# Length-masked state-space convolution, then gated MLP with per-sequence low-rank adapters

A Trainium2 kernel in raw Bass, and a series of changes to it. Each change is traced through the code, then its result is given.

The first phase builds a convolution kernel per head on the vector, scalar and tensor engines, stores it to DRAM, reloads it as Toeplitz tiles and convolves on the tensor engine; the masked result plus the residual replaces `xt`. The second phase runs `SW` = 4 sweeps of `UNITS` = 72 weight units, loaded by the sync engine into `NSLOT` = 3 slots of `raw`. The scalar engine copies each unit to `whi` in `split_hi`, the vector engine subtracts into `wlo` in `split_lo`, and `passes` multiplies high and low parts in three matmuls. Counting semaphores order all of it: `s_raw`, `s_whi`, `s_wlo` and `s_unit` carry a unit from load to release, while `s_ev`, `s_xlo`, `s_xres`, `s_xst` and `s_out` order activations, residual loads and output stores. The pool engine gathers the adapters that `idx` selects into DRAM and saves the first phase's result to `x1_d`.

## The inputs

The reference program's inputs, by name, type and shape:

~~~text
x: float32 [32, 64, 1024]
itok_B_8_3872: int32 [32]
itok_B_2_6: int32 [32]
L0_cond_log_dt: float32 [64]
L0_cond_C: float32 [64, 64, 2]
L0_cond_log_A_real: float32 [64, 64]
L0_cond_A_imag: float32 [64, 64]
L0_cond_D: float32 [64]
L1_cond_W_gate: float32 [2752, 1024]
L1_cond_W_up: float32 [2752, 1024]
L1_cond_W_down: float32 [1024, 2752]
L1_cond_A_gate: float32 [1, 16, 16, 1024]
L1_cond_B_gate: float32 [1, 16, 2752, 16]
L1_cond_A_up: float32 [1, 16, 16, 1024]
L1_cond_B_up: float32 [1, 16, 2752, 16]
L1_cond_A_down: float32 [1, 16, 16, 2752]
L1_cond_B_down: float32 [1, 16, 1024, 16]
~~~

## The kernel

This version passes the check below.

~~~python
from contextlib import ExitStack
import numpy as np
import concourse.bass as bass
from concourse import mybir
F32 = mybir.dt.float32
F32R = mybir.dt.float32r
I32 = mybir.dt.int32
ALU = mybir.AluOpType
ACT = mybir.ActivationFunctionType
P = 128
B, H, L = 32, 64, 1024
F = 2752
R, RANK = 16, 16
C = L // P
G = 8
BG = B // G
SW = 4
T = B * H // SW
HB = H * BG
FT = F // P
FR = F - FT * P
KT = FT + 1
NS = 64
NA = 32
KPAD = P + L
HG = 8
NG = H // HG
NTT = 4
NCV = 4
GU0 = 3
TD0 = GU0 + 2 * FT
DN0 = TD0 + 3
UNITS = DN0 + 3 * C
NSLOT = 3
UW = 10
assert UNITS % NSLOT == 0 and GU0 % NSLOT == 0 and (2 * FT) % 6 == 0
GUT = C + 1
TDT = (8, 8, 6)
DNT = (8, 8, 7)
EV_TG, EV_TU, EV_L, EV_GU, EV_TD, EV_Y = 0, 1, 2, 3, 3 + FT, 5 + FT
EVS = EV_Y + C
HIS = 4 + FT
SIL = 2 + FT
GATHERS = 17
ACS = 1 + FT
CA, CB, CPOS, CMASK, CPH, CAL, CBE, CNAL = 0, 32, 64, 72, 80, 81, 82, 83
NC_ = 84
MAGIC = 12582912.0
TWO_PI = 6.283185307179586
PI_A = 6.28125
PI_B = 1014 / 2 ** 19
PI_C = TWO_PI - PI_A - PI_B
LN_A = 0.693359375
LN_B = 0.6931471805599453 - LN_A
SIN_SCALE = float(np.nextafter(np.float32(TWO_PI), np.float32(0)))
def build(nc, xt_d, xn_d, idx_d, len_d, par_d, cst_d, wgu_d, wl_d, bgu_d, wd_d, wdl_d, bd_d,
          ag_d, au_d, ad_d, out_d):
    k_d = nc.dram_tensor("k_pad", [H, KPAD], F32, kind="Internal")
    x1_d = nc.dram_tensor("x1_keep", [P, G, C, HB], F32, kind="Internal").ap()
    bgs_d = nc.dram_tensor("bgu_sel", [SW, FT + 1, P, 2 * P], F32, kind="Internal").ap()
    bds_d = nc.dram_tensor("bd_sel", [SW, C, P, 2, P], F32, kind="Internal").ap()
    ags_d = nc.dram_tensor("a_gate_sel", [SW, P, C * P], F32, kind="Internal").ap()
    aus_d = nc.dram_tensor("a_up_sel", [SW, P, C * P], F32, kind="Internal").ap()
    ads_d = nc.dram_tensor("a_down_sel", [SW, P, KT * P], F32, kind="Internal").ap()
    k_ap = k_d.ap()
    with ExitStack() as ctx:
        START = (nc.sbuf_base + 31) // 32 * 32
        ARENA = 206 * 1024
        ctx.enter_context(nc.sbuf_tensor("arena", [P, ARENA], mybir.dt.uint8))
        class Region:
            def __init__(self, start):
                self.at = start
            def take(self, name, shape, dt=F32):
                t = nc.alloc_sbuf_tensor_at(name, [P, *shape], dt, offset=self.at)
                self.at += (int(np.prod(shape)) * 4 + 31) // 32 * 32
                assert self.at <= START + ARENA, (name, self.at)
                return t
        common = Region(START)
        raw = common.take("raw", [NSLOT, UW * P])
        whi = common.take("whi", [NSLOT, UW * P], F32R)
        wlo = common.take("wlo", [NSLOT, UW * P], F32R)
        cst = common.take("cst", [NC_])
        idx = common.take("idx", [2 * B], I32)
        a = Region(common.at)
        xt = a.take("xt", [G, C, H, BG])
        tt = a.take("tt", [NTT, L])
        xn = a.take("xn", [2, NTT, C * B])
        split_at = a.at
        par = a.take("par", [6, H])
        leni = a.take("leni", [B], I32)
        lenf = a.take("lenf", [B])
        mask = a.take("mask", [C, B])
        ctmp = a.take("ctmp", [2, C * B])
        zero = a.take("zero", [P])
        sm = {n: a.take("sm_" + n, [2 * H if n in ("z", "ek", "er", "ep", "es") else H]) for n in (
            "z", "ek", "er", "ep", "es", "dre", "dim", "r", "rc", "v", "kk", "cs", "sn", "ed", "er1", "ei",
            "nr", "ni", "u1", "u2", "u3", "u4", "ar", "den", "c1", "c2")}
        eki = a.take("eki", [2 * H], I32)
        tb = {n: a.take("tb_" + n, [HG, NA]) for n in (
            "p", "k", "f", "g", "fc", "f2", "g2", "f3", "q1", "q2", "m1", "m2", "s1", "co1", "s2", "t1", "t2",
            "gg", "e2")}
        ksb = a.take("ksb", [HG, NA])
        a_all = a.take("a_all", [KT, R * RANK])
        a_sel = a.take("a_sel", [KT * P])
        b = Region(common.at)
        acthi = b.take("acthi", [KT, T], F32R)
        actlo = b.take("actlo", [KT, T], F32R)
        b.at = max(b.at, split_at)
        xhi = b.take("xhi", [C, T], F32R)
        xlo = b.take("xlo", [C, T], F32R)
        tghi = b.take("tghi", [2, T], F32R)
        tglo = b.take("tglo", [2, T], F32R)
        sg = b.take("sg", [3, T])
        upc = b.take("upc", [T])
        atmp = b.take("atmp", [3, T])
        xstage = b.take("xstage", [2, T])
        xres = b.take("xres", [2, T])
        ostage = b.take("ostage", [2, T])
        ps = [ctx.enter_context(nc.psum_tensor(f"ps{i}", [P, 512], F32)) for i in range(8)]
        def sem(name):
            return ctx.enter_context(nc.semaphore(name))
        s_in = sem("s_in")
        s_idx = sem("s_idx")
        s_xt = sem("s_xt")
        s_xn = [sem(f"s_xn{i}") for i in range(2)]
        s_zero = sem("s_zero")
        s_zst = sem("s_zst")
        s_chain = sem("s_chain")
        s_small = sem("s_small")
        s_smallA = sem("s_smallA")
        s_arg = sem("s_arg")
        s_trig = sem("s_trig")
        s_tab = sem("s_tab")
        s_kmm = sem("s_kmm")
        s_ksb = sem("s_ksb")
        s_kst = sem("s_kst")
        s_tt = [sem(f"s_tt{i}") for i in range(NTT)]
        s_conv = sem("s_conv")
        s_cev = sem("s_cev")
        s_x1 = sem("s_x1")
        s_x1st = sem("s_x1st")
        s_bg = sem("s_bg")
        s_al = sem("s_al")
        s_acp = sem("s_acp")
        s_ast = sem("s_ast")
        s_raw = [sem(f"s_raw{i}") for i in range(NSLOT)]
        s_whi = sem("s_whi")
        s_wlo = sem("s_wlo")
        s_unit = sem("s_unit")
        s_ev = sem("s_ev")
        s_hi = sem("s_hi")
        s_sil = sem("s_sil")
        s_t = sem("s_t")
        s_act = sem("s_act")
        s_xhi = sem("s_xhi")
        s_xlo = sem("s_xlo")
        s_xst = [sem(f"s_xst{i}") for i in range(2)]
        s_xres = [sem(f"s_xres{i}") for i in range(2)]
        s_out = [sem(f"s_out{i}") for i in range(2)]
        block = ctx.enter_context(nc.Block())
        @block.sync
        def _(sp):
            sp.dma_start(idx[0:1, 0:B], idx_d).then_inc(s_idx, 16)
            sp.dma_start(cst[:, :], cst_d).then_inc(s_in, 16)
            sp.dma_start(par[:, :, :], par_d).then_inc(s_in, 16)
            sp.dma_start(leni[:, :], bass.AP(tensor=len_d.tensor, offset=0, ap=[[0, P], [1, B]])).then_inc(s_in, 16)
            for g in range(0, G, 2):
                sp.dma_start(xt[:, g:g + 2], xt_d[:, g:g + 2]).then_inc(s_xt, 16)
            sp.wait_ge(s_zero, 1)
            sp.dma_start(k_ap[:, 0:P], zero[0:H, :]).then_inc(s_zst, 16)
            sp.wait_ge(s_zst, 16)
            def toeplitz(h, slot):
                src = bass.AP(tensor=k_d, offset=h * KPAD + 1, ap=[[1, P], [1, L]])
                sp.dma_start(tt[:, slot, :], src).then_inc(s_tt[slot], 16)
            def residual(q, slot):
                sp.dma_start(xn[:, slot, :, :], xn_d[q]).then_inc(s_xn[slot], 16)
            sp.wait_ge(s_kst, 16)
            for h in range(HG):
                if h >= NTT:
                    sp.wait_ge(s_conv, h - NTT + 1)
                toeplitz(h, h % NTT)
                if h % NTT == 0:
                    residual(h // NTT, h // NTT)
            with sp.Fori(1, NG) as g:
                sp.wait_ge(s_kst, 16 * (g + 1))
                for i in range(HG):
                    sp.wait_ge(s_conv, HG * g + i - NTT + 1)
                    toeplitz(HG * g + i, i % NTT)
                    if i % NTT == 0:
                        sp.wait_ge(s_x1, HG * g + i - NTT)
                        residual(2 * g + i // NTT, i // NTT)
            def load(j, m, first, second, n0):
                slot = m % NSLOT
                if n0 is not None:
                    sp.wait_ge(s_wlo, n0 - NSLOT + 1)
                for dst, src in (first, second):
                    sp.dma_start(raw[:, slot, dst[0] * P:dst[1] * P], src).then_inc(s_raw[slot], 16)
            def head_units(j, n0):
                sp.wait_ge(s_bg, 16 * GATHERS * (j + 1))
                for m, src in ((0, ags_d), (1, aus_d)):
                    load(j, m, ((0, 4), src[j, :, 0:4 * P]), ((4, 8), src[j, :, 4 * P:8 * P]),
                         None if n0 is None else n0 + m)
                load(j, 2, ((0, 8), wl_d), ((8, 10), bgs_d[j, FT]), None if n0 is None else n0 + 2)
            def body_units(j):
                n0 = UNITS * j
                with sp.Fori(0, FT // 3) as t:
                    for q in range(6):
                        half = q % 2
                        load(j, GU0 + q,
                             ((0, 8), wgu_d[3 * t + q // 2, :, half * C * P:(half + 1) * C * P]),
                             ((8, 9), bgs_d[j, 3 * t + q // 2, :, half * P:(half + 1) * P]),
                             n0 + GU0 + 6 * t + q)
                k0 = 0
                for u, k in enumerate(TDT):
                    load(j, TD0 + u, ((0, 4), ads_d[j, :, k0 * P:(k0 + 4) * P]),
                         ((4, k), ads_d[j, :, (k0 + 4) * P:(k0 + k) * P]), n0 + TD0 + u)
                    k0 += k
                with sp.Fori(0, C) as c:
                    for u in range(3):
                        n = n0 + DN0 + 3 * c + u
                        if u < 2:
                            load(j, DN0 + u, ((0, 4), wd_d[c, :, u * 8 * P:(u * 8 + 4) * P]),
                                 ((4, 8), wd_d[c, :, (u * 8 + 4) * P:(u + 1) * 8 * P]), n)
                        else:
                            load(j, DN0 + u, ((0, 5), wd_d[c, :, 16 * P:21 * P]),
                                 ((5, 7), bds_d[j, c].rearrange("p g n -> p (g n)")), n)
            sp.wait_ge(s_ast, 16 * 3 * SW)
            head_units(0, None)
            with sp.Fori(0, SW - 1) as j:
                body_units(j)
                head_units(j + 1, UNITS * (j + 1))
            body_units(SW - 1)
        @block.gpsimd
        def _(pool):
            pool.memset(zero[:, :], 0.0).then_inc(s_zero, 1)
            pool.wait_ge(s_idx, 16)
            pool.wait_ge(s_xt, 16 * 4)
            def gather_b(j):
                pool.dma_start(bds_d[j, :, 0:FR, :, :], wdl_d).then_inc(s_bg, 16)
                for b8 in range(8):
                    r = pool.value_load(idx[0:1, bass.ds(8 * j + b8, 1)], min_val=0, max_val=R - 1)
                    pool.dma_start(bgs_d[j, :, b8 * RANK:(b8 + 1) * RANK, :], bgu_d[r]).then_inc(s_bg, 16)
                    p0 = FR + (b8 % BG) * RANK
                    pool.dma_start(bds_d[j, :, p0:p0 + RANK, b8 // BG, :], bd_d[r]).then_inc(s_bg, 16)
            gather_b(0)
            for m, (src, dst, kt) in enumerate(((ag_d, ags_d, C), (au_d, aus_d, C), (ad_d, ads_d, KT))):
                if m:
                    pool.wait_ge(s_ast, 16 * SW * m)
                pool.dma_start(a_all[:, 0:kt, :], src).then_inc(s_al, 16)
                pool.wait_ge(s_al, 16 * (m + 1))
                with pool.Fori(0, SW) as j:
                    pool.wait_ge(s_ast, 16 * (SW * m + j))
                    sel = a_sel[:, 0:kt * P].rearrange("p (k n) -> p k n", n=P)
                    for b8 in range(8):
                        r = pool.value_load(idx[0:1, bass.ds(8 * j + b8, 1)], min_val=0, max_val=R - 1)
                        pool.tensor_copy(sel[:, :, b8 * RANK:(b8 + 1) * RANK],
                                         a_all[:, 0:kt, bass.ds(r * RANK, RANK)]).then_inc(s_acp, 1)
                    pool.wait_ge(s_acp, 8 * (SW * m + j + 1))
                    pool.wait_ge(s_al, 16 * (m + 1))
                    pool.dma_start(dst[j], a_sel[:, 0:kt * P]).then_inc(s_ast, 16)
            pool.wait_ge(s_ast, 16 * 3 * SW)
            pool.wait_ge(s_x1, H)
            for j in range(SW):
                pool.dma_start(x1_d[:, 2 * j:2 * j + 2],
                               xt[:, 2 * j:2 * j + 2].rearrange("p g c h b -> p g c (h b)")).then_inc(s_x1st, 16)
            with pool.Fori(1, SW) as j:
                pool.wait_ge(s_bg, 16 * GATHERS * j)
                pool.wait_ge(s_x1st, 16 * SW)
                gather_b(j)
        @block.tensor
        def _(pe):
            def k_group(g):
                pe.wait_ge(s_tab, g + 1)
                for i in range(HG):
                    last = nc.tensor.matmul(ps[7][0:NA, i * NA:(i + 1) * NA], tb["gg"][:, i, :], tb["e2"][:, i, :],
                                            start=True, stop=True)
                last.then_inc(s_kmm, 1)
            def conv(h, slot, wait, first=False):
                pe.wait_ge(s_tt[slot], wait)
                if not first:
                    pe.wait_ge(s_cev, h - NCV + 1)
                for d in range(C):
                    mov = xt[:, :, 0:C - d, h, :].rearrange("p g c b -> p c g b")
                    last = nc.tensor.matmul(ps[slot][:, d * B:C * B], tt[:, slot, d * P:(d + 1) * P], mov,
                                            start=(d == 0), stop=(d == C - 1), skip_group_check=True)
                last.then_inc(s_conv, 1)
            k_group(0)
            k_group(1)
            pe.wait_ge(s_xt, 16 * 4)
            for h in range(NTT):
                conv(h, h, 16, first=True)
            for h in range(NTT, HG):
                conv(h, h % NTT, 32)
            k_group(2)
            with pe.Fori(1, NG - 2) as g:
                for i in range(HG):
                    conv(HG * g + i, i % NTT, 16 * (2 * g + i // NTT + 1))
                k_group(g + 2)
            for g in (NG - 2, NG - 1):
                for i in range(HG):
                    conv(HG * g + i, i % NTT, 16 * (2 * g + i // NTT + 1))
            def passes(out, slot, k, hi, lo, start, stop, rows=P):
                w_hi = whi[0:rows, slot, k * P:(k + 1) * P]
                w_lo = wlo[0:rows, slot, k * P:(k + 1) * P]
                nc.tensor.matmul(out, w_hi, hi, start=start, stop=False, skip_group_check=True)
                nc.tensor.matmul(out, w_hi, lo, start=False, stop=False, skip_group_check=True)
                return nc.tensor.matmul(out, w_lo, hi, start=False, stop=stop, skip_group_check=True)
            def x_tiles(bank, slot, stop):
                for k in range(C):
                    last = passes(ps[bank][:, :], slot, k, xhi[:, k, :], xlo[:, k, :], k == 0, stop and k == C - 1)
                return last
            def sweep(j):
                n0 = UNITS * j
                for m in range(2):
                    pe.wait_ge(s_wlo, n0 + m + 1)
                    for k in range(C):
                        if m == 0:
                            pe.wait_ge(s_xlo, C * j + k + 1)
                        last = passes(ps[m][:, :], m, k, xhi[:, k, :], xlo[:, k, :], k == 0, k == C - 1)
                    last.then_inc(s_unit, 1)
                pe.wait_ge(s_wlo, n0 + 3)
                x_tiles(2, 2, False)
                pe.wait_ge(s_t, 3 * j + 2)
                passes(ps[2][:, :], 2, 8, tghi[:, 0, :], tglo[:, 0, :], False, False)
                passes(ps[2][:, :], 2, 9, tghi[:, 1, :], tglo[:, 1, :], False, True).then_inc(s_unit, 1)
                with pe.Fori(0, FT // 3) as t:
                    for q in range(6):
                        bank, slot = (GU0 + q) % 6, q % NSLOT
                        pe.wait_ge(s_wlo, n0 + GU0 + 6 * t + q + 1)
                        if q % 2 == 0:
                            pe.wait_ge(s_ev, EVS * j + 3 * t + q // 2 + 1)
                        x_tiles(bank, slot, False)
                        passes(ps[bank][:, :], slot, C, tghi[:, q % 2, :], tglo[:, q % 2, :],
                               False, True).then_inc(s_unit, 1)
                k0 = 0
                for u, kt in enumerate(TDT):
                    pe.wait_ge(s_wlo, n0 + TD0 + u + 1)
                    pe.wait_ge(s_act, ACS * j + min(k0 + kt + 1, ACS))
                    for k in range(kt):
                        kk, rows = k0 + k, P if k0 + k < FT else FR
                        last = passes(ps[6][:, :], u, k, acthi[0:rows, kk, :], actlo[0:rows, kk, :],
                                      kk == 0, kk == FT, rows)
                    last.then_inc(s_unit, 1)
                    k0 += kt
                def output(c, bank):
                    for u, kt in enumerate(DNT):
                        pe.wait_ge(s_wlo, n0 + DN0 + 3 * c + u + 1)
                        if u == 0:
                            pe.wait_ge(s_ev, EVS * j + EV_Y + c - 1)
                        for k in range(min(kt, FT - 8 * u)):
                            last = passes(ps[bank][:, :], u, k, acthi[:, 8 * u + k, :], actlo[:, 8 * u + k, :],
                                          u + k == 0, False)
                        if u == 2:
                            pe.wait_ge(s_t, 3 * j + 3)
                            for g in range(2):
                                cols = slice(g * HB, (g + 1) * HB)
                                last = passes(ps[bank][:, cols], u, 5 + g, acthi[:, FT, cols], actlo[:, FT, cols],
                                              False, True)
                        last.then_inc(s_unit, 1)
                with pe.Fori(0, C // 2) as c2:
                    output(2 * c2, 7)
                    output(2 * c2 + 1, 6)
            with pe.Fori(0, SW) as j:
                sweep(j)
        @block.scalar
        def _(act):
            act.wait_ge(s_small, 1)
            nc.scalar.activation(sm["sn"][:, :], sm["r"][:, :], ACT.Sin, scale=SIN_SCALE).then_inc(s_smallA, 1)
            nc.scalar.activation(sm["cs"][:, :], sm["rc"][:, :], ACT.Sin, scale=SIN_SCALE).then_inc(s_smallA, 1)
            def tables(g):
                act.wait_ge(s_arg, g + 1)
                nc.scalar.activation(tb["m1"][:], tb["q1"][:], ACT.Exp).then_inc(s_trig, 1)
                nc.scalar.activation(tb["m2"][:], tb["q2"][:], ACT.Exp).then_inc(s_trig, 1)
                nc.scalar.activation(tb["s1"][:], tb["f"][:], ACT.Sin, scale=SIN_SCALE).then_inc(s_trig, 1)
                nc.scalar.activation(tb["co1"][:], tb["fc"][:], ACT.Sin, scale=SIN_SCALE).then_inc(s_trig, 1)
                nc.scalar.activation(tb["s2"][:], tb["f3"][:], ACT.Sin, scale=SIN_SCALE).then_inc(s_trig, 1)
                act.wait_ge(s_ksb, g + 1)
                dst = k_ap[bass.ds(HG * g, HG), P:KPAD].rearrange("h (a b) -> a h b", b=NA)
                act.dma_start(dst, ksb[0:NA, :, :]).then_inc(s_kst, 16)
                act.wait_ge(s_kst, 16 * (g + 1))
            with act.Fori(0, NG) as g:
                tables(g)
            def split_hi(unit, m, cols, first=False):
                loads, n = unit
                slot = m % NSLOT
                act.wait_ge(s_raw[slot], loads)
                if not first:
                    act.wait_ge(s_unit, n - NSLOT + 1)
                nc.scalar.activation(whi[:, slot, 0:cols * P], raw[:, slot, 0:cols * P], ACT.Copy).then_inc(s_whi, 1)
            def unit(j, m, t=0):
                return (UNITS // NSLOT * 32 * j + 32 * (m // NSLOT + 1) + 64 * t, UNITS * j + m + 6 * t)
            def t_hi(j, e):
                act.wait_ge(s_ev, EVS * j + e + 1)
                nc.scalar.activation(tghi[:, e, :], atmp[:, e, :], ACT.Copy).then_inc(s_hi, 1)
            def act_hi(j, ev, k, slot, rows=P):
                act.wait_ge(s_ev, ev + 1)
                nc.scalar.activation(acthi[0:rows, bass.ds(k, 1), :].rearrange("p a n -> p (a n)"),
                                     atmp[0:rows, slot, :], ACT.Copy).then_inc(s_hi, 1)
            def x_hi(c, src):
                nc.scalar.activation(xhi[:, c, :], src, ACT.Copy).then_inc(s_xhi, 1)
            def x1_chunk(j, c):
                return x1_d[:, bass.ds(2 * j, 2), c, :]
            def by_group(tile):
                return tile.rearrange("p (g n) -> p g n", g=2)
            def residual_in(j, c):
                act.wait_ge(s_ev, EVS * j + (EV_Y + c - 1 if c >= 2 else 0))
                act.dma_start(by_group(xres[:, c % 2, :]), x1_chunk(j, c)).then_inc(s_xres[c % 2], 16)
            def next_x_in(j, c):
                act.wait_ge(s_xlo, C * (j + 1) + max(c - 1, 0))
                act.dma_start(by_group(xstage[:, c % 2, :]), x1_chunk(j + 1, c)).then_inc(s_xst[c % 2], 16)
            def store(j, c):
                act.wait_ge(s_ev, EVS * j + EV_Y + c + 1)
                act.dma_start(out_d[:, bass.ds(2 * j, 2), c, :],
                              by_group(ostage[:, c % 2, :])).then_inc(s_out[c % 2], 16)
            def steps_gu(j, t, look):
                for q in range(6):
                    m = GU0 + 1 + q
                    look(m + 2, t)
                    act.wait_ge(s_unit, UNITS * j + m + 6 * t)
                    i3, bank = q // 2, (GU0 + q) % 6
                    if q % 2 == 0:
                        nc.scalar.activation(sg[:, i3, :], ps[bank][:, :], ACT.Silu).then_inc(s_sil, 1)
                    else:
                        act_hi(j, EVS * j + EV_GU + 3 * t + i3, 3 * t + i3, i3)
            def sweep(j, last):
                def look(m, t=0):
                    if m < UNITS:
                        cols = (GUT if m < TD0 else TDT[m - TD0] if m < DN0 else DNT[(m - DN0) % 3])
                        cols = UW if m == 2 else C if m < 2 else cols
                        split_hi(unit(j, m, t), m, cols)
                    elif not last:
                        split_hi(unit(j + 1, m - UNITS), m, C)
                look(2)
                act.wait_ge(s_unit, UNITS * j + 1)
                look(3)
                t_hi(j, 0)
                look(4)
                t_hi(j, 1)
                look(5)
                act.wait_ge(s_unit, UNITS * j + 3)
                nc.scalar.activation(sg[0:FR, 2, :], ps[2][0:FR, :], ACT.Silu).then_inc(s_sil, 1)
                nc.scalar.activation(upc[0:FR, :], ps[2][FR:P, :], ACT.Copy).then_inc(s_sil, 1)
                act.wait_ge(s_x1st, 16 * SW)
                act_hi(j, EVS * j + EV_L, FT, 2, FR)
                with act.Fori(0, FT // 3 - 1) as t:
                    steps_gu(j, t, look)
                steps_gu(j, FT // 3 - 1, lambda m, t: look(m + 6 * t))
                for m in (46, 47, 48):
                    look(m + 2)
                act.wait_ge(s_ev, EVS * j + EV_TD + 2)
                nc.scalar.activation(acthi[FR:P, FT, :], atmp[FR:P, 0, :], ACT.Copy).then_inc(s_hi, 1)
                for c in range(2):
                    residual_in(j, c)
                    if not last:
                        next_x_in(j, c)
                for c in range(C):
                    look(DN0 + 3 * c + 3)
                    if c:
                        store(j, c - 1)
                    if c and c + 1 < C:
                        residual_in(j, c + 1)
                        if not last:
                            next_x_in(j, c + 1)
                    if not last:
                        act.wait_ge(s_xst[c % 2], 16 * (C // 2) * j + 16 * (c // 2 + 1))
                        x_hi(c, xstage[:, c % 2, :])
                    for m in range(DN0 + 3 * c + 4, min(DN0 + 3 * c + 6, UNITS + 2)):
                        look(m)
                store(j, C - 1)
            act.wait_ge(s_x1, H)
            act.wait_ge(s_ast, 16 * 3 * SW)
            for c in range(C):
                x_hi(c, xt[:, 0:2, c, :, :].rearrange("p g h b -> p g (h b)"))
                if c < 2:
                    split_hi(unit(0, c), c, C, first=True)
            with act.Fori(0, SW - 1) as j:
                sweep(j, False)
            sweep(SW - 1, True)
            for i in range(2):
                act.wait_ge(s_out[i], 16 * SW * C // 2)
        @block.vector
        def _(dve):
            V = nc.vector
            count = [0]
            def link(ins):
                count[0] += 1
                ins.then_inc(s_chain, 1)
                dve.wait_ge(s_chain, count[0])
            dve.wait_ge(s_in, 16 * 3)
            def exp(dst, z, n):
                k, r, p, s = (sm[x][:, 0:n] for x in ("ek", "er", "ep", "es"))
                link(V.tensor_scalar(p, z, 88.0, -87.0, ALU.min, ALU.max))
                link(V.tensor_scalar(k, p, 1.4426950408889634, MAGIC, ALU.mult, ALU.add))
                link(V.tensor_scalar(k, k, MAGIC, None, ALU.subtract))
                link(V.scalar_tensor_tensor(r, k, -LN_A, p, ALU.mult, ALU.add))
                link(V.scalar_tensor_tensor(r, k, -LN_B, r, ALU.mult, ALU.add))
                link(V.tensor_scalar(p, r, 1.0 / 5040, 1.0 / 720, ALU.mult, ALU.add))
                for f in (120, 24, 6, 2, 1):
                    link(V.tensor_tensor(p, p, r, ALU.mult))
                    link(V.tensor_scalar(p, p, 1.0 / f, None, ALU.add))
                link(V.tensor_tensor(p, p, r, ALU.mult))
                link(V.tensor_scalar(p, p, 1.0, None, ALU.add))
                link(V.tensor_scalar(s, k, 127.0, None, ALU.add))
                link(V.tensor_copy(eki[:, 0:n], s))
                link(V.tensor_scalar(eki[:, 0:n], eki[:, 0:n], 23, None, ALU.logical_shift_left))
                link(V.tensor_tensor(dst, p, eki[:, 0:n].bitcast(F32), ALU.mult))
            dt, are = sm["z"][:, 0:H], sm["z"][:, H:2 * H]
            exp(sm["z"][:, :], par[:, 0:2, :].rearrange("p a h -> p (a h)"), 2 * H)
            link(V.tensor_scalar(sm["ar"][:], are, -1.0, None, ALU.mult))
            link(V.tensor_tensor(sm["dre"][:], sm["ar"][:], dt, ALU.mult))
            link(V.tensor_tensor(sm["dim"][:], par[:, 2, :], dt, ALU.mult))
            kk, v, r, rc = (sm[x][:] for x in ("kk", "v", "r", "rc"))
            link(V.tensor_scalar(kk, sm["dim"][:], 1.0 / TWO_PI, MAGIC, ALU.mult, ALU.add))
            link(V.tensor_scalar(kk, kk, MAGIC, None, ALU.subtract))
            link(V.scalar_tensor_tensor(v, kk, -PI_A, sm["dim"][:], ALU.mult, ALU.add))
            link(V.scalar_tensor_tensor(v, kk, -PI_B, v, ALU.mult, ALU.add))
            link(V.scalar_tensor_tensor(v, kk, -PI_C, v, ALU.mult, ALU.add))
            link(V.tensor_scalar(v, v, 1.0 / TWO_PI, None, ALU.mult))
            link(V.tensor_scalar(kk, v, MAGIC, MAGIC, ALU.add, ALU.subtract))
            link(V.tensor_tensor(r, v, kk, ALU.subtract))
            link(V.tensor_scalar(v, r, 0.25, None, ALU.add))
            link(V.tensor_scalar(kk, v, MAGIC, MAGIC, ALU.add, ALU.subtract))
            V.tensor_tensor(rc, v, kk, ALU.subtract).then_inc(s_small, 1)
            exp(sm["ed"][:], sm["dre"][:], H)
            dve.wait_ge(s_smallA, 2)
            cr, ci = par[:, 3, :], par[:, 4, :]
            s = {n: sm[n][:] for n in sm}
            link(V.tensor_tensor(s["er1"], s["ed"], s["cs"], ALU.mult))
            link(V.tensor_scalar(s["er1"], s["er1"], 1.0, None, ALU.subtract))
            link(V.tensor_tensor(s["ei"], s["ed"], s["sn"], ALU.mult))
            def product(dr, di, ar_, ai_, br, bi, op_r, op_i):
                link(V.tensor_tensor(s["u1"], ar_, br, ALU.mult))
                link(V.tensor_tensor(s["u2"], ai_, bi, ALU.mult))
                link(V.tensor_tensor(dr, s["u1"], s["u2"], op_r))
                link(V.tensor_tensor(s["u3"], ai_, br, ALU.mult))
                link(V.tensor_tensor(s["u4"], ar_, bi, ALU.mult))
                link(V.tensor_tensor(di, s["u3"], s["u4"], op_i))
            product(s["nr"], s["ni"], cr, ci, s["er1"], s["ei"], ALU.subtract, ALU.add)
            link(V.tensor_tensor(s["u1"], s["ar"], s["ar"], ALU.mult))
            link(V.tensor_tensor(s["u2"], par[:, 2, :], par[:, 2, :], ALU.mult))
            link(V.tensor_tensor(s["den"], s["u1"], s["u2"], ALU.add))
            link(V.reciprocal(s["den"], s["den"]))
            product(s["er1"], s["ei"], s["nr"], s["ni"], s["ar"], par[:, 2, :], ALU.add, ALU.subtract)
            link(V.tensor_tensor(s["er1"], s["er1"], s["den"], ALU.mult))
            link(V.tensor_tensor(s["ei"], s["ei"], s["den"], ALU.mult))
            al, be, nal = (cst[:, x:x + 1] for x in (CAL, CBE, CNAL))
            link(V.tensor_scalar(s["u1"], s["ei"], be, None, ALU.mult))
            link(V.scalar_tensor_tensor(s["c1"], s["er1"], al, s["u1"], ALU.mult, ALU.add))
            link(V.tensor_scalar(s["u1"], s["er1"], be, None, ALU.mult))
            link(V.scalar_tensor_tensor(s["c2"], s["ei"], nal, s["u1"], ALU.mult, ALU.add))
            link(V.tensor_copy(lenf[:, :], leni[:, :]))
            for c in range(C):
                link(V.tensor_scalar(mask[:, c, :], lenf[:, :], cst[:, CPOS + c:CPOS + c + 1], None, ALU.is_gt))
            prologue = count[0]
            def over_steps(x, g):
                return x[:, bass.ds(HG * g, HG)].unsqueeze(2).broadcast_to([P, HG, NA])
            def over_heads(col):
                return cst[:, col:col + NA].unsqueeze(1).broadcast_to([P, HG, NA])
            STEPS = 18
            def tables(g, wait_prev):
                done = [0]
                def step(ins):
                    ins.then_inc(s_chain, 1)
                    done[0] += 1
                    dve.wait_ge(s_chain, prologue + STEPS * g + done[0])
                t = {n: tb[n][:] for n in tb}
                for col, f in ((CA, "f"), (CB, "f2")):
                    step(V.tensor_tensor(t["p"], over_steps(sm["r"], g), over_heads(col), ALU.mult))
                    step(V.tensor_scalar(t["k"], t["p"], MAGIC, MAGIC, ALU.add, ALU.subtract))
                    step(V.tensor_tensor(t[f], t["p"], t["k"], ALU.subtract))
                for src, ph, tmp, dst in (("f", 0.25, "g", "fc"), ("f2", cst[:, CPH:CPH + 1], "g2", "f3")):
                    step(V.tensor_scalar(t[tmp], t[src], ph, None, ALU.add))
                    step(V.tensor_scalar(t["k"], t[tmp], MAGIC, MAGIC, ALU.add, ALU.subtract))
                    step(V.tensor_tensor(t[dst], t[tmp], t["k"], ALU.subtract))
                step(V.tensor_tensor(t["q1"], over_steps(sm["dre"], g), over_heads(CA), ALU.mult))
                V.tensor_tensor(t["q2"], over_steps(sm["dre"], g), over_heads(CB), ALU.mult).then_inc(s_arg, 1)
                dve.wait_ge(s_trig, 5 * g + 5)
                step(V.tensor_tensor(t["t1"], t["co1"], over_steps(sm["c1"], g), ALU.mult))
                step(V.tensor_tensor(t["t2"], t["s1"], over_steps(sm["c2"], g), ALU.mult))
                step(V.tensor_tensor(t["t1"], t["t1"], t["t2"], ALU.add))
                if wait_prev:
                    dve.wait_ge(s_kmm, g)
                step(V.tensor_tensor(t["gg"], t["t1"], t["m1"], ALU.mult))
                V.tensor_tensor(t["e2"], t["s2"], t["m2"], ALU.mult).then_inc(s_tab, 1)
            def k_out(g, wait_store):
                dve.wait_ge(s_kmm, g + 1)
                if wait_store:
                    dve.wait_ge(s_kst, 16 * g)
                kf = ksb[0:NA, :, :].rearrange("p h b -> p (h b)")
                V.tensor_copy(kf, ps[7][0:NA, 0:HG * NA]).then_inc(s_chain, 1)
                dve.wait_ge(s_chain, prologue + STEPS * g + STEPS)
                dst = ksb[0:1, :, 0:1].rearrange("p h b -> p (h b)")
                V.tensor_tensor(dst, dst, par[0:1, 5, bass.ds(HG * g, HG)], ALU.add).then_inc(s_ksb, 1)
            def evacuate(h, slot, quad, loads):
                tmp = ctmp[:, slot % 2, :]
                dve.wait_ge(s_conv, h + 1)
                V.tensor_tensor(tmp, ps[slot][:, 0:C * B], mask[:].rearrange("p c b -> p (c b)"),
                                ALU.mult).then_inc(s_cev, 1)
                dve.wait_ge(s_cev, h + 1)
                x = xt[:, :, :, h, :].rearrange("p g c b -> p c g b")
                if slot == 0:
                    dve.wait_ge(s_xn[quad], loads)
                V.tensor_tensor(x, xn[:, quad, slot, :].rearrange("p (c g b) -> p c g b", c=C, g=G),
                                tmp.rearrange("p (c g b) -> p c g b", c=C, g=G), ALU.add).then_inc(s_x1, 1)
            tables(0, False)
            k_out(0, False)
            tables(1, True)
            k_out(1, True)
            dve.wait_ge(s_xt, 16 * 4)
            with dve.Fori(0, NG - 2) as g:
                for i in range(NTT):
                    evacuate(HG * g + i, i, 0, 16 * (g + 1))
                tables(g + 2, True)
                for i in range(NTT, HG):
                    evacuate(HG * g + i, i % NTT, 1, 16 * (g + 1))
                k_out(g + 2, True)
            with dve.Fori(NG - 2, NG) as g:
                for i in range(HG):
                    evacuate(HG * g + i, i % NTT, i // NTT, 16 * (g + 1))
            def split_lo(n, m, cols):
                slot = m % NSLOT
                dve.wait_ge(s_whi, n + 1)
                V.tensor_tensor(wlo[:, slot, 0:cols * P], raw[:, slot, 0:cols * P],
                                whi[:, slot, 0:cols * P].bitcast(F32), ALU.subtract).then_inc(s_wlo, 1)
            def x_lo(n, c, src):
                dve.wait_ge(s_xhi, n)
                V.tensor_tensor(xlo[:, c, :], src, xhi[:, c, :].bitcast(F32), ALU.subtract).then_inc(s_xlo, 1)
            lmask = cst[:, CMASK:CMASK + 8].rearrange("p (g b) -> p g b", g=2)
            def evac_t(j, m):
                dve.wait_ge(s_unit, UNITS * j + m + 1)
                for g in range(2):
                    cols = slice(g * HB, (g + 1) * HB)
                    ins = V.tensor_tensor(atmp[:, m, cols].rearrange("p (h b) -> p h b", b=BG),
                                          ps[m][:, cols].rearrange("p (h b) -> p h b", b=BG),
                                          lmask[:, g:g + 1, :].broadcast_to([P, H, BG]), ALU.mult)
                ins.then_inc(s_ev, 1)
                dve.wait_ge(s_hi, HIS * j + m + 1)
                V.tensor_tensor(tglo[:, m, :], atmp[:, m, :], tghi[:, m, :].bitcast(F32),
                                ALU.subtract).then_inc(s_t, 1)
            def act_lo(hi_count, k, slot, rows=P):
                dve.wait_ge(s_hi, hi_count)
                one = bass.ds(k, 1)
                V.tensor_tensor(actlo[0:rows, one, :].rearrange("p a n -> p (a n)"), atmp[0:rows, slot, :],
                                acthi[0:rows, one, :].rearrange("p a n -> p (a n)").bitcast(F32),
                                ALU.subtract).then_inc(s_act, 1)
            def steps_gu(j, t, look):
                for q in range(6):
                    m = GU0 + 1 + q
                    look(m + 2, t)
                    if q % 2:
                        i3, bank = q // 2, (GU0 + q) % 6
                        dve.wait_ge(s_unit, UNITS * j + m + 6 * t)
                        dve.wait_ge(s_sil, SIL * j + 2 + 3 * t + i3 + 1)
                        V.tensor_tensor(atmp[:, i3, :], sg[:, i3, :], ps[bank][:, :], ALU.mult).then_inc(s_ev, 1)
                        act_lo(HIS * j + 3 + 3 * t + i3 + 1, 3 * t + i3, i3)
            def sweep(j, last):
                def look(m, t=0):
                    if m < UNITS:
                        cols = (GUT if m < TD0 else TDT[m - TD0] if m < DN0 else DNT[(m - DN0) % 3])
                        cols = UW if m == 2 else C if m < 2 else cols
                        split_lo(UNITS * j + m + 6 * t, m, cols)
                    elif not last:
                        split_lo(UNITS * j + m, m, C)
                look(2)
                look(3)
                evac_t(j, 0)
                look(4)
                evac_t(j, 1)
                look(5)
                dve.wait_ge(s_sil, SIL * j + 2)
                V.tensor_tensor(atmp[0:FR, 2, :], sg[0:FR, 2, :], upc[0:FR, :], ALU.mult).then_inc(s_ev, 1)
                act_lo(HIS * j + 3, FT, 2, FR)
                with dve.Fori(0, FT // 3 - 1) as t:
                    steps_gu(j, t, look)
                steps_gu(j, FT // 3 - 1, lambda m, t: look(m + 6 * t))
                for m in (46, 47, 48):
                    look(m + 2)
                dve.wait_ge(s_unit, UNITS * j + DN0)
                for g in range(2):
                    rows, cols = slice(g * FR, (g + 1) * FR), slice(g * HB, (g + 1) * HB)
                    V.tensor_tensor(atmp[FR:P, 0, cols].rearrange("p (h b) -> p h b", b=BG),
                                    ps[6][rows, cols].rearrange("p (h b) -> p h b", b=BG),
                                    lmask[rows, g:g + 1, :].broadcast_to([FR, H, BG]), ALU.mult).then_inc(s_ev, 1)
                dve.wait_ge(s_hi, HIS * j + HIS)
                V.tensor_tensor(actlo[FR:P, FT, :], atmp[FR:P, 0, :], acthi[FR:P, FT, :].bitcast(F32),
                                ALU.subtract).then_inc(s_t, 1)
                for c in range(C):
                    if not last:
                        x_lo(C * (j + 1) + c + 1, c, xstage[:, c % 2, :])
                    for m in range(DN0 + 3 * c + 1, DN0 + 3 * c + 4):
                        if m + 2 < UNITS + 2:
                            look(m + 2)
                    dve.wait_ge(s_unit, UNITS * j + DN0 + 3 * c + 3)
                    dve.wait_ge(s_xres[c % 2], 16 * (C // 2) * j + 16 * (c // 2 + 1))
                    dve.wait_ge(s_out[c % 2], 16 * (C // 2) * j + 16 * (c // 2))
                    V.tensor_tensor(ostage[:, c % 2, :], ps[7 - c % 2][:, :], xres[:, c % 2, :],
                                    ALU.add).then_inc(s_ev, 1)
            dve.wait_ge(s_x1, H)
            for c in range(C):
                x_lo(c + 1, c, xt[:, 0:2, c, :, :].rearrange("p g h b -> p g (h b)"))
                if c < 2:
                    split_lo(c, c, C)
            with dve.Fori(0, SW - 1) as j:
                sweep(j, False)
            sweep(SW - 1, True)
def constants():
    p = np.arange(P)
    cst = np.zeros((P, NC_), np.float32)
    cst[:, CA:CA + NA] = NA * np.arange(NA)
    cst[:, CB:CB + NA] = np.arange(NA)
    cst[:, CPOS:CPOS + C] = P * np.arange(C)[None, :] + p[:, None]
    cst[:, CMASK:CMASK + 8] = 0.5 * (p[:, None] // RANK == np.arange(8)[None, :])
    cst[:, CPH] = np.where(p < NS, 0.25, 0.0)
    cst[:, CAL] = np.where(p < NS, 2.0, 0.0)
    cst[:, CBE] = np.where(p < NS, 0.0, -2.0)
    cst[:, CNAL] = -cst[:, CAL]
    return cst
def layouts(x, itok_B_8_3872, itok_B_2_6, L0_cond_log_dt, L0_cond_C, L0_cond_log_A_real, L0_cond_A_imag,
            L0_cond_D, L1_cond_W_gate, L1_cond_W_up, L1_cond_W_down, L1_cond_A_gate, L1_cond_B_gate,
            L1_cond_A_up, L1_cond_B_up, L1_cond_A_down, L1_cond_B_down):
    c = np.ascontiguousarray
    a = {}
    xs = np.asarray(x).reshape(G, BG, H, C, P).transpose(4, 0, 3, 2, 1)
    a["xt"] = c(xs[::-1])
    a["xn"] = c(xs.transpose(3, 0, 2, 1, 4).reshape(H // NTT, NTT, P, C * B).transpose(0, 2, 1, 3))
    a["idx"] = c(np.asarray(itok_B_2_6).reshape(1, B))
    a["len"] = c(np.asarray(itok_B_8_3872).reshape(1, B))
    rows = lambda v: np.broadcast_to(np.asarray(v)[None, :], (P, H))
    twice = lambda m: np.concatenate([np.asarray(m).T, np.asarray(m).T], 0)
    Cc = np.asarray(L0_cond_C)
    a["par"] = c(np.stack([rows(L0_cond_log_dt), twice(L0_cond_log_A_real), twice(L0_cond_A_imag),
                           twice(Cc[..., 0]), twice(Cc[..., 1]), rows(L0_cond_D)], 1))
    a["cst"] = constants()
    FW = FT * P
    tiles = lambda w: np.asarray(w)[:FW].reshape(FT, P, C, P).transpose(0, 3, 2, 1).reshape(FT, P, C * P)
    wg, wu = np.asarray(L1_cond_W_gate), np.asarray(L1_cond_W_up)
    a["wgu"] = c(np.concatenate([tiles(wg), tiles(wu)], 2))
    rest = lambda w: w[FW:].reshape(FR, C, P).transpose(2, 1, 0)
    a["wl"] = c(np.concatenate([rest(wg), rest(wu)], 2).reshape(P, C * P))
    bg, bu = (np.asarray(v)[0].transpose(0, 2, 1) for v in (L1_cond_B_gate, L1_cond_B_up))
    bgu = np.zeros((R, FT + 1, RANK, 2 * P), np.float32)
    for n, v in enumerate((bg, bu)):
        bgu[:, :FT, :, n * P:(n + 1) * P] = v[:, :, :FW].reshape(R, RANK, FT, P).transpose(0, 2, 1, 3)
    bgu[:, FT, :, 0:FR] = bg[:, :, FW:]
    bgu[:, FT, :, P + FR:2 * P] = bu[:, :, FW:]
    a["bgu"] = bgu
    wd = np.asarray(L1_cond_W_down)
    a["wd"] = c(wd[:, :FW].reshape(C, P, FT, P).transpose(0, 3, 2, 1).reshape(C, P, FT * P))
    wdl = wd[:, FW:].reshape(C, P, FR).transpose(0, 2, 1)
    a["wdl"] = c(np.stack([wdl, wdl], 2))
    bd = np.asarray(L1_cond_B_down)[0]
    a["bd"] = c(bd.reshape(R, C, P, RANK).transpose(0, 1, 3, 2))
    amat = lambda v: np.asarray(v)[0].reshape(R * RANK, C, P).transpose(2, 1, 0)
    a["ag"], a["au"] = c(amat(L1_cond_A_gate)), c(amat(L1_cond_A_up))
    ad = np.zeros((P, KT, R * RANK), np.float32)
    v = np.asarray(L1_cond_A_down)[0].reshape(R * RANK, F)
    ad[:, :FT] = v[:, :FW].reshape(R * RANK, FT, P).transpose(2, 1, 0)
    ad[:FR, FT] = v[:, FW:].T
    a["ad"] = ad
    return a
ORDER = ("xt", "xn", "idx", "len", "par", "cst", "wgu", "wl", "bgu", "wd", "wdl", "bd", "ag", "au", "ad")
def program(arrays):
    import concourse.bacc as bacc
    nc = bacc.Bacc("TRN2", target_bir_lowering=False, num_devices=1)
    args = [nc.dram_tensor(n, arrays[n].shape, mybir.dt.from_np(arrays[n].dtype), kind="ExternalInput").ap()
            for n in ORDER]
    out = nc.dram_tensor("out", (P, G, C, HB), F32, kind="ExternalOutput").ap()
    build(nc, *args, out)
    return nc
def kernel(**inputs):
    from concourse.bass_utils import run_bass_kernel_spmd
    arrays = layouts(**inputs)
    nc = program(arrays)
    r = run_bass_kernel_spmd(nc, [arrays], core_ids=[0])
    y = r.results[0]["out"].reshape(P, G, C, H, BG)
    return np.ascontiguousarray(y.transpose(1, 4, 3, 2, 0)).reshape(B, H, L)
~~~

## The check

Each version is built for the chip and then run in the instruction-level simulator with its race detector on. The run must end, and the outputs must be finite and agree with the reference within bounds. A version can fail by a data race (a PSUM bank conflict among them), a semaphore race, a deadlock, NaN or inf, wrong values, a read of memory that it has not written, or a refusal by the build. The simulator fills memory that was never written with NaN and refuses most reads of bytes that still belong to an earlier tile.

## Change 1, to the kernel above

~~~diff
--- before.py
+++ after.py
@@ -426,11 +426,9 @@
                 def look(m, t=0):
                     if m < UNITS:
                         cols = (GUT if m < TD0 else TDT[m - TD0] if m < DN0 else DNT[(m - DN0) % 3])
-                        cols = UW if m == 2 else C if m < 2 else cols
                         split_hi(unit(j, m, t), m, cols)
                     elif not last:
-                        split_hi(unit(j + 1, m - UNITS), m, C)
-                look(2)
+                        split_hi(unit(j + 1, m - UNITS), m, C if m < UNITS + 2 else UW)
                 act.wait_ge(s_unit, UNITS * j + 1)
                 look(3)
                 t_hi(j, 0)
~~~

On the scalar engine, the change removes `look(2)` and the width override for units 0 to 2 from `sweep`, and gives `look` the width `UW` for unit `UNITS + 2`. Two things are to be checked: whether `whi` slot 2 holds all of each sweep's unit 2 before `split_lo` reads it, and whether each `s_whi` count awaited by `split_lo` stands for the unit it processes.

The prologue calls `split_hi` for units 0 and 1 under `if c < 2`, and the first `look` in `sweep` is now `look(3)`. At its end, with `c` = 7, `look(DN0 + 3 * c + 3)` is unit 72, and `range(DN0 + 3 * c + 4, min(DN0 + 3 * c + 6, UNITS + 2))` is `range(73, 74)`. The value 74 is never passed, so the `UW` branch is dead and no instruction copies unit 2 of any sweep into `whi` slot 2.

The vector engine keeps its own `look(2)`. In sweep 0 that is `split_lo` of unit 2, which waits for `s_whi` at 3. The prologue gives 2, and the third increment comes from the scalar engine's `look(3)`, which fills slot 0.

The scalar engine first writes slot 2 in `look(5)`, behind `t_hi(j, 0)`. That call needs `s_ev` from `evac_t(j, 0)`, which stands after this `split_lo` in the vector program. The subtract therefore reads ten tiles of `whi` slot 2 that nothing has written. Later `s_whi` counts in sweep 0 are one unit off as well, but their waits stand behind this read.

Verdict: it reads memory that it has not written, or goes out of bounds.

Result: the version read memory that it had not written, or went out of bounds.

~~~text
RuntimeError: Attempt to read data for sbuf tensor whi_50 (id: 8) accessed memory that's uninitialized
~~~

## Change 2, to the kernel above

~~~diff
--- before.py
+++ after.py
@@ -249,7 +249,6 @@
                 pool.dma_start(a_all[:, 0:kt, :], src).then_inc(s_al, 16)
                 pool.wait_ge(s_al, 16 * (m + 1))
                 with pool.Fori(0, SW) as j:
-                    pool.wait_ge(s_ast, 16 * (SW * m + j))
                     sel = a_sel[:, 0:kt * P].rearrange("p (k n) -> p k n", n=P)
                     for b8 in range(8):
                         r = pool.value_load(idx[0:1, bass.ds(8 * j + b8, 1)], min_val=0, max_val=R - 1)
@@ -258,6 +257,8 @@
                     pool.wait_ge(s_acp, 8 * (SW * m + j + 1))
                     pool.wait_ge(s_al, 16 * (m + 1))
                     pool.dma_start(dst[j], a_sel[:, 0:kt * P]).then_inc(s_ast, 16)
+                    pool.wait_ge(s_ast, 16 * (SW * m + j + 1))
+                    pool.wait_ge(s_al, 16 * (m + 1))
             pool.wait_ge(s_ast, 16 * 3 * SW)
             pool.wait_ge(s_x1, H)
             for j in range(SW):
@@ -403,7 +404,8 @@
             def by_group(tile):
                 return tile.rearrange("p (g n) -> p g n", g=2)
             def residual_in(j, c):
-                act.wait_ge(s_ev, EVS * j + (EV_Y + c - 1 if c >= 2 else 0))
+                if c >= 2:
+                    act.wait_ge(s_ev, EVS * j + EV_Y + c - 1)
                 act.dma_start(by_group(xres[:, c % 2, :]), x1_chunk(j, c)).then_inc(s_xres[c % 2], 16)
             def next_x_in(j, c):
                 act.wait_ge(s_xlo, C * (j + 1) + max(c - 1, 0))
@@ -426,11 +428,9 @@
                 def look(m, t=0):
                     if m < UNITS:
                         cols = (GUT if m < TD0 else TDT[m - TD0] if m < DN0 else DNT[(m - DN0) % 3])
-                        cols = UW if m == 2 else C if m < 2 else cols
                         split_hi(unit(j, m, t), m, cols)
                     elif not last:
-                        split_hi(unit(j + 1, m - UNITS), m, C)
-                look(2)
+                        split_hi(unit(j + 1, m - UNITS), m, C if m < UNITS + 2 else UW)
                 act.wait_ge(s_unit, UNITS * j + 1)
                 look(3)
                 t_hi(j, 0)
@@ -464,15 +464,15 @@
                     if not last:
                         act.wait_ge(s_xst[c % 2], 16 * (C // 2) * j + 16 * (c // 2 + 1))
                         x_hi(c, xstage[:, c % 2, :])
-                    for m in range(DN0 + 3 * c + 4, min(DN0 + 3 * c + 6, UNITS + 2)):
+                    for m in range(DN0 + 3 * c + 4, DN0 + 3 * c + 6):
                         look(m)
                 store(j, C - 1)
             act.wait_ge(s_x1, H)
             act.wait_ge(s_ast, 16 * 3 * SW)
             for c in range(C):
                 x_hi(c, xt[:, 0:2, c, :, :].rearrange("p g h b -> p g (h b)"))
-                if c < 2:
-                    split_hi(unit(0, c), c, C, first=True)
+                if c < NSLOT:
+                    split_hi(unit(0, c), c, C if c < 2 else UW, first=True)
             with act.Fori(0, SW - 1) as j:
                 sweep(j, False)
             sweep(SW - 1, True)
@@ -657,11 +657,9 @@
                 def look(m, t=0):
                     if m < UNITS:
                         cols = (GUT if m < TD0 else TDT[m - TD0] if m < DN0 else DNT[(m - DN0) % 3])
-                        cols = UW if m == 2 else C if m < 2 else cols
                         split_lo(UNITS * j + m + 6 * t, m, cols)
                     elif not last:
-                        split_lo(UNITS * j + m, m, C)
-                look(2)
+                        split_lo(UNITS * j + m, m, C if m < UNITS + 2 else UW)
                 look(3)
                 evac_t(j, 0)
                 look(4)
@@ -687,19 +685,22 @@
                 for c in range(C):
                     if not last:
                         x_lo(C * (j + 1) + c + 1, c, xstage[:, c % 2, :])
-                    for m in range(DN0 + 3 * c + 1, DN0 + 3 * c + 4):
-                        if m + 2 < UNITS + 2:
-                            look(m + 2)
+                    for m in range(DN0 + 3 * c + 3, DN0 + 3 * c + 6):
+                        look(m)
                     dve.wait_ge(s_unit, UNITS * j + DN0 + 3 * c + 3)
                     dve.wait_ge(s_xres[c % 2], 16 * (C // 2) * j + 16 * (c // 2 + 1))
-                    dve.wait_ge(s_out[c % 2], 16 * (C // 2) * j + 16 * (c // 2))
+                    if c >= 2:
+                        dve.wait_ge(s_out[c % 2], 16 * (C // 2) * j + 16 * (c // 2))
                     V.tensor_tensor(ostage[:, c % 2, :], ps[7 - c % 2][:, :], xres[:, c % 2, :],
                                     ALU.add).then_inc(s_ev, 1)
+                if not last:
+                    for i in range(2):
+                        dve.wait_ge(s_out[i], 16 * (C // 2) * (j + 1))
             dve.wait_ge(s_x1, H)
             for c in range(C):
                 x_lo(c + 1, c, xt[:, 0:2, c, :, :].rearrange("p g h b -> p g (h b)"))
-                if c < 2:
-                    split_lo(c, c, C)
+                if c < NSLOT:
+                    split_lo(c, c, C if c < 2 else UW)
             with dve.Fori(0, SW - 1) as j:
                 sweep(j, False)
             sweep(SW - 1, True)
~~~

The change moves both splits of unit 2 to the prologue or the previous sweep's end, and moves or narrows waits on `s_ast`, `s_ev` and `s_out`. Two things are to be checked: whether both splits of unit `UNITS + 2` can run before the final `store` without a circular wait, and whether `xres` and `ostage` slots are free when first reused in the next sweep.

At `c` = 7 the scalar loop reaches `look(74)`. It waits for `s_unit` at 72(j+1), the end of unit 71, and for `s_raw[2]`, whose load waits for `s_wlo` at 72(j+1). The vector engine splits unit 71 at `c` = 6, and the matmuls of units 69 to 71 wait for `s_ev` at 34j+32, the add of chunk 5. That add waits for no store of this sweep later than chunk 3. None of this needs `store(j, C - 1)`. `split_lo` of unit 74 then finds `s_whi` at 72j+75, and the add of chunk 7 follows and releases the store. Three prologue splits plus units 3 to 74 give one split per unit.

`residual_in` for `c` below 2 stands behind `act.wait_ge(s_ev, EVS * j + EV_TD + 2)`, 34j+26, which exceeds the 34j increments of earlier sweeps, so both `xres` slots have been read. Each `ostage` slot takes four stores of 16 per sweep, and the vector engine waits for `s_out[i]` at 64(j+1) before the next sweep. On the pool, every `a_sel` store is awaited before the next iteration's copies.

Verdict: it passes the check.

Result: the version passed the check.

## Change 3, on top of change 2

~~~diff
--- before.py
+++ after.py
@@ -699,8 +699,8 @@
             dve.wait_ge(s_x1, H)
             for c in range(C):
                 x_lo(c + 1, c, xt[:, 0:2, c, :, :].rearrange("p g h b -> p g (h b)"))
-                if c < NSLOT:
-                    split_lo(c, c, C if c < 2 else UW)
+                if c < 2:
+                    split_lo(c, c, C)
             with dve.Fori(0, SW - 1) as j:
                 sweep(j, False)
             sweep(SW - 1, True)
~~~

In the vector engine's prologue, the change limits `split_lo` to units 0 and 1, each at width `C`. Two things are to be checked: whether each `s_wlo` count awaited by the tensor and sync engines stands for the unit they go on to use or replace, and whether `wlo` slot 2 holds the first sweep's unit 2 before `passes` reads it.

After the prologue `s_wlo` stands at 2, for units 0 and 1. The vector `sweep` of the version it starts from opens with `look(3)`, so its next split is unit 3, into slot 0. That `split_lo` waits for `s_whi` at 4: the scalar prologue gives 3 and its `look(3)` the fourth. Its increment makes `s_wlo` 3. The tensor engine's `pe.wait_ge(s_wlo, n0 + 3)` takes 3 for unit 2, and the sync engine's load of unit 5 takes it as leave to replace `raw` slot 2. In fact it stands for unit 3.

Unit 2 then runs `x_tiles(2, 2, False)`. `whi` slot 2 is filled by the scalar prologue at width `UW`, but the first `split_lo` that writes `wlo` slot 2 is unit 5. It waits for `s_whi` at 6, and the scalar `look(5)` behind that waits for `s_unit` at 3, the end of unit 2 itself.

The third matmul of the first `passes` call therefore reads a `wlo` slot that nothing has written. The shortfall also leaves 287 increments against a final wait for 288, but unit 2 comes first.

Verdict: it reads memory that it has not written, or goes out of bounds.

Result: the version read memory that it had not written, or went out of bounds.

~~~text
RuntimeError: Attempt to read data for sbuf tensor wlo_51 (id: 9) accessed memory that's uninitialized
~~~

## Change 4, to the kernel above

~~~diff
--- before.py
+++ after.py
@@ -235,14 +235,14 @@
             pool.memset(zero[:, :], 0.0).then_inc(s_zero, 1)
             pool.wait_ge(s_idx, 16)
             pool.wait_ge(s_xt, 16 * 4)
-            def gather_b(j):
+            for j in range(SW):
                 pool.dma_start(bds_d[j, :, 0:FR, :, :], wdl_d).then_inc(s_bg, 16)
+            with pool.Fori(0, SW) as j:
                 for b8 in range(8):
                     r = pool.value_load(idx[0:1, bass.ds(8 * j + b8, 1)], min_val=0, max_val=R - 1)
                     pool.dma_start(bgs_d[j, :, b8 * RANK:(b8 + 1) * RANK, :], bgu_d[r]).then_inc(s_bg, 16)
                     p0 = FR + (b8 % BG) * RANK
                     pool.dma_start(bds_d[j, :, p0:p0 + RANK, b8 // BG, :], bd_d[r]).then_inc(s_bg, 16)
-            gather_b(0)
             for m, (src, dst, kt) in enumerate(((ag_d, ags_d, C), (au_d, aus_d, C), (ad_d, ads_d, KT))):
                 if m:
                     pool.wait_ge(s_ast, 16 * SW * m)
@@ -256,17 +256,36 @@
                         pool.tensor_copy(sel[:, :, b8 * RANK:(b8 + 1) * RANK],
                                          a_all[:, 0:kt, bass.ds(r * RANK, RANK)]).then_inc(s_acp, 1)
                     pool.wait_ge(s_acp, 8 * (SW * m + j + 1))
-                    pool.wait_ge(s_al, 16 * (m + 1))
                     pool.dma_start(dst[j], a_sel[:, 0:kt * P]).then_inc(s_ast, 16)
             pool.wait_ge(s_ast, 16 * 3 * SW)
             pool.wait_ge(s_x1, H)
             for j in range(SW):
                 pool.dma_start(x1_d[:, 2 * j:2 * j + 2],
                                xt[:, 2 * j:2 * j + 2].rearrange("p g c h b -> p g c (h b)")).then_inc(s_x1st, 16)
-            with pool.Fori(1, SW) as j:
-                pool.wait_ge(s_bg, 16 * GATHERS * j)
-                pool.wait_ge(s_x1st, 16 * SW)
-                gather_b(j)
+            pool.wait_ge(s_x1st, 16 * SW)
+            def x1_chunk(j, c):
+                return x1_d[:, bass.ds(2 * j, 2), c, :]
+            def store(j, c):
+                pool.wait_ge(s_ev, EVS * j + EV_Y + c + 1)
+                pool.dma_start(out_d[:, bass.ds(2 * j, 2), c, :],
+                               ostage[:, c % 2, :].rearrange("p (g n) -> p g n", g=2)).then_inc(s_out[c % 2], 16)
+            def sweep(j, last):
+                for c in range(C):
+                    pool.wait_ge(s_ev, EVS * j + (EV_Y + c - 1 if c >= 2 else 0))
+                    pool.dma_start(xres[:, c % 2, :].rearrange("p (g n) -> p g n", g=2),
+                                   x1_chunk(j, c)).then_inc(s_xres[c % 2], 16)
+                    if not last:
+                        pool.wait_ge(s_xlo, C * (j + 1) + max(c - 1, 0))
+                        pool.dma_start(xstage[:, c % 2, :].rearrange("p (g n) -> p g n", g=2),
+                                       x1_chunk(j + 1, c)).then_inc(s_xst[c % 2], 16)
+                    if c:
+                        store(j, c - 1)
+                store(j, C - 1)
+            with pool.Fori(0, SW - 1) as j:
+                sweep(j, False)
+            sweep(SW - 1, True)
+            for i in range(2):
+                pool.wait_ge(s_out[i], 16 * SW * C // 2)
         @block.tensor
         def _(pe):
             def k_group(g):
@@ -398,20 +417,6 @@
                                      atmp[0:rows, slot, :], ACT.Copy).then_inc(s_hi, 1)
             def x_hi(c, src):
                 nc.scalar.activation(xhi[:, c, :], src, ACT.Copy).then_inc(s_xhi, 1)
-            def x1_chunk(j, c):
-                return x1_d[:, bass.ds(2 * j, 2), c, :]
-            def by_group(tile):
-                return tile.rearrange("p (g n) -> p g n", g=2)
-            def residual_in(j, c):
-                act.wait_ge(s_ev, EVS * j + (EV_Y + c - 1 if c >= 2 else 0))
-                act.dma_start(by_group(xres[:, c % 2, :]), x1_chunk(j, c)).then_inc(s_xres[c % 2], 16)
-            def next_x_in(j, c):
-                act.wait_ge(s_xlo, C * (j + 1) + max(c - 1, 0))
-                act.dma_start(by_group(xstage[:, c % 2, :]), x1_chunk(j + 1, c)).then_inc(s_xst[c % 2], 16)
-            def store(j, c):
-                act.wait_ge(s_ev, EVS * j + EV_Y + c + 1)
-                act.dma_start(out_d[:, bass.ds(2 * j, 2), c, :],
-                              by_group(ostage[:, c % 2, :])).then_inc(s_out[c % 2], 16)
             def steps_gu(j, t, look):
                 for q in range(6):
                     m = GU0 + 1 + q
@@ -449,24 +454,13 @@
                     look(m + 2)
                 act.wait_ge(s_ev, EVS * j + EV_TD + 2)
                 nc.scalar.activation(acthi[FR:P, FT, :], atmp[FR:P, 0, :], ACT.Copy).then_inc(s_hi, 1)
-                for c in range(2):
-                    residual_in(j, c)
-                    if not last:
-                        next_x_in(j, c)
                 for c in range(C):
-                    look(DN0 + 3 * c + 3)
-                    if c:
-                        store(j, c - 1)
-                    if c and c + 1 < C:
-                        residual_in(j, c + 1)
-                        if not last:
-                            next_x_in(j, c + 1)
                     if not last:
                         act.wait_ge(s_xst[c % 2], 16 * (C // 2) * j + 16 * (c // 2 + 1))
                         x_hi(c, xstage[:, c % 2, :])
-                    for m in range(DN0 + 3 * c + 4, min(DN0 + 3 * c + 6, UNITS + 2)):
-                        look(m)
-                store(j, C - 1)
+                    for m in range(DN0 + 3 * c + 1, DN0 + 3 * c + 4):
+                        if m + 2 < UNITS + 2:
+                            look(m + 2)
             act.wait_ge(s_x1, H)
             act.wait_ge(s_ast, 16 * 3 * SW)
             for c in range(C):
@@ -476,8 +470,6 @@
             with act.Fori(0, SW - 1) as j:
                 sweep(j, False)
             sweep(SW - 1, True)
-            for i in range(2):
-                act.wait_ge(s_out[i], 16 * SW * C // 2)
         @block.vector
         def _(dve):
             V = nc.vector
~~~

The change issues all adapter gathers up front on the pool queue and moves the `xres`, `xstage` and output transfers there from the scalar queue. Two things are to be checked: whether the pool's order of waits on `s_ev` and `s_xlo` lets every transfer proceed, and whether `s_bg` at `16 * GATHERS * (j + 1)` means that `bgs_d[j]` and `bds_d[j]` are complete.

Pool iteration `c` loads `xres` after `s_ev` at 34j, or 34j+25+c from `c` = 2 on, then `xstage` after `s_xlo` at 8(j+1)+max(c-1, 0). Then `store(j, c - 1)` waits for `s_ev` at 34j+26+c, the add of chunk c-1. That add needs chunk c-1 in `xres` and `xstage`, both issued one iteration earlier, and the store of chunk c-3, issued two iterations earlier. The awaited `x_lo` of chunk c-2 precedes its add in the vector program, and the prologue supplies the first 8. No wait depends on a later pool transfer.

`s_bg` counts 4 copies of `wdl_d` and 64 gathers, 1088 in all. The first threshold, 272, is only 17 transfers, while sweep 0's gathers end with the 20th, so that count alone proves nothing. But `sp.wait_ge(s_ast, 16 * 3 * SW)` precedes `head_units(0, None)`, and 192 is the full count of 12 stores issued on the pool queue after all 68. The Trainium skill's page "DMA: Bandwidth & Descriptors" says all 16 engines post a +1 for a SWDGE transfer, each landing after every earlier write from that engine. Every `bgs_d[j]` and `bds_d[j]` is complete by then.

Verdict: it passes the check.

Result: the version passed the check.

## Change 5, on top of change 2

~~~diff
--- before.py
+++ after.py
@@ -657,9 +657,11 @@
                 def look(m, t=0):
                     if m < UNITS:
                         cols = (GUT if m < TD0 else TDT[m - TD0] if m < DN0 else DNT[(m - DN0) % 3])
+                        cols = UW if m == 2 else C if m < 2 else cols
                         split_lo(UNITS * j + m + 6 * t, m, cols)
                     elif not last:
-                        split_lo(UNITS * j + m, m, C if m < UNITS + 2 else UW)
+                        split_lo(UNITS * j + m, m, C)
+                look(2)
                 look(3)
                 evac_t(j, 0)
                 look(4)
~~~

On the vector engine, the change puts `look(2)` and the width override back into `sweep`, and makes `look` use width `C` for every unit from `UNITS` on. Two things are to be checked: whether `wlo` slot 2 is written only when `passes` is not reading it, and whether `s_wlo` rises exactly once per unit, as its waiters assume.

The version it starts from splits unit 2 in the prologue under `if c < NSLOT`, and unit 74 at `c` = 7. Both calls stay. The restored `look(2)` in sweep 0 is a second `split_lo(2, 2, UW)`, whose only wait, `s_whi` at 3, the prologue's call has already passed. `passes` for unit 2 wait for `s_wlo` at 3, which the prologue gives, so nothing keeps the second write of `wlo` slot 2 apart from them.

`s_wlo` thus rises twice for unit 2, and its third increment has a further reader. The sync engine's load of unit 5 waits for `n0 - NSLOT + 1`, which is 3, and then overwrites `raw` slot 2, its first transfer taking `s_raw[2]` from 32 to 48.

`look(2)` comes five `x_lo` calls after that release and reads `raw` slot 2. Behind `s_whi` at 3, `s_raw[2]` is awaited only at 32, so the read is unordered against unit 5's weights. This is met before the conflict with `passes`: unit 2's matmuls stand behind units 0 and 1, and unit 0 needs all eight `x_lo`.

Verdict: it fails with a data race.

Result: the version failed with a data race.

~~~text
RaceCondition: Single-core race (core 0)
READ(raw_49) without proper synchronization with prior op WRITE(raw_49) that updates s_raw2 to 48, but this READ only waited on s_raw2 >= 32. The prior op is SDMA packets on HWDGE queue of SP (qSPDynamicHW) engines 0,1,2,3,4,5,6,7,8,9,10,11,12,13,14,15 (#99 on engine 0).
Prior Instruction I-334 :  SP DMACopy out=[dt.float32@raw_49_set+2560:[[3840, 128], [1, 1024]], R64[SP_bcreg0_lo:SP_bcreg0_hi]] in=[dt.float32@wgu_set:R[SP_tmp_332][[2048, 128], [1, 1024]], R64[SP_bcreg0_lo:SP_bcreg0_hi]] queue=qSPDynamicHW mode=Copy oob_is_err=True cce_op=AluOpType.bypass single_packet=False ant_dge_precooked=True  update:S[s_raw2]+=16
[cut]
~~~
